# A change to a kernel

A Trainium2 kernel in raw Bass. Each change is traced through the code before it is run; then its result is given, and at the end why.

## The inputs

From the reference program:

~~~python
kernel_name = 'mk_early_fusion_d1_tok_img256_r4_b49295'
~~~

The reference program's inputs, by name, type and shape:

~~~text
x: float32 [8, 64, 56, 56]
txt: float32 [8, 128, 64]
L0_tok_W1: float32 [576, 64]
L0_tok_b1: float32 [64]
L0_tok_W2: float32 [64, 576]
L0_tok_b2: float32 [576]
L0_tok_W3: float32 [576, 64]
L0_tok_b3: float32 [64]
L0_attn_Wq: float32 [64, 64]
L0_attn_Wk: float32 [32, 64]
L0_attn_Wv: float32 [32, 64]
L0_attn_Wo: float32 [64, 64]
L0_ffn_attention_mask: float32 [8, 1, 1, 1024]
L0_ffn_wr: float32 [64, 1]
L0_ffn_br: float32 [1]
L0_ffn_w1: float32 [64, 256]
L0_ffn_b1: float32 [256]
L0_ffn_w2: float32 [256, 64]
L0_ffn_b2: float32 [64]
~~~

## The kernel

This version passes the check below. Parts that the changes do not touch are left out, as marked.

~~~python
from contextlib import ExitStack
import concourse.bass as bass
from concourse import mybir
ALU = mybir.AluOpType
ACT = mybir.ActivationFunctionType
F32 = mybir.dt.float32
BF16 = mybir.dt.bfloat16
U32 = mybir.dt.uint32
AX_X = mybir.AxisListType.X
P = 128
TILE = 512
B, C, H, W = 8, 64, 56, 56
IMG = H * W
TXT = 128
S = IMG + TXT
NH, KV, HD = 8, 4, 8
GROUPS = 2
GH = NH // GROUPS
GKV = KV // GROUPS
KB = -(-S // P)
QB = TILE // P
Q_TILES = [(0, TILE // 2)] + [(t0, min(TILE, S - t0)) for t0 in range(TILE // 2, S, TILE)]
QT = len(Q_TILES)
VW = 32
HEAD_ROWS = 6 * HD
HALF = 64
MAX_PARTS = 2
MASKS = 5
Q_TERM = (0, 0, 0, 1, 1, 2)
K_TERM = (0, 1, 2, 0, 1, 0)
P_RING = 3
S_RING = 3
M_RING = 2
O_RING = 4
AHEAD = 6
STEP_B = 2
PAIRS = B // 2
KS = 3
SHIFTS = KS * KS
UNITS_T = 2 * KS
TEXT_AT = 3
PH, PW = H + 2, W + 2
IMG_ROWS = 8
CT = IMG_ROWS * W
CTILES = H // IMG_ROWS
PARTS = 3
TERMS = len(Q_TERM)
VB = 8
V_PARTS = -(-KB // VB)
EPS = 1e-5
GATE_RING = 4
# ... lines 52 to 57 stand in the diff
TILES = [(t0, min(TILE, S - t0)) for t0 in range(0, S, TILE)]
ALL_TILES = [(q, t0, w) for q in range(PAIRS) for t0, w in TILES]
def tokens(nc, x, txt, conv_w, conv_b, proj_w, tables, h0_out, q_terms, k_terms, v_blocks):
    w1p, w1b, w2p, w2b, w3p, w3b = conv_w
    b1, b2, b3 = conv_b
    wq, wq_turned, wk, wk_turned, wv = proj_w
    centre, mean, cos, sin, identity = tables
    with ExitStack() as ctx:
        def sbuf(name, shape, dt=F32):
            return ctx.enter_context(nc.sbuf_tensor(name, shape, dt))
        def psum(name, shape):
            return ctx.enter_context(nc.psum_tensor(name, shape, F32))
        def sem(name):
            return ctx.enter_context(nc.semaphore(name))
        x_both = sbuf("x_both", [P, PH, PW])
        x_taps = sbuf("x_taps", [P, 2, PH, PW])
        txt_in = sbuf("txt_in", [TXT, P])
        w1p_sb = sbuf("w1p_sb", [P, KS, C])
        w1b_sb = sbuf("w1b_sb", [P, KS, P])
        w2p_sb = sbuf("w2p_sb", [P, KS, P])
        w2b_sb = sbuf("w2b_sb", [P, KS, P])
        w3p_sb = sbuf("w3p_sb", [P, KS, C])
        w3b_sb = sbuf("w3b_sb", [P, KS, P])
        wq_sb = sbuf("wq_sb", [P, 2, P])
        wk_sb = sbuf("wk_sb", [P, 2, C])
        wv_sb = sbuf("wv_sb", [P, C])
        b1_sb = sbuf("b1_sb", [P, 1])
        b2_sb = sbuf("b2_sb", [P, UNITS_T])
        b3_sb = sbuf("b3_sb", [P, 1])
        centre_sb = sbuf("centre_sb", [P, P])
        mean_sb = sbuf("mean_sb", [P, P])
        ident_sb = sbuf("ident_sb", [P, P])
        cos_sb = sbuf("cos_sb", [P, S])
        sin_sb = sbuf("sin_sb", [P, S])
        h1 = sbuf("h1", [P, 2, CT])
        gate = sbuf("gate", [P, GATE_RING, CT])
        gated = sbuf("gated", [P, GATE_RING, CT])
        h0 = sbuf("h0", [P, S])
        square = sbuf("square", [P, CT])
        std = sbuf("std", [P, CT])
        rstd = sbuf("rstd", [P, CT])
        eps_sb = sbuf("eps_sb", [P, 1])
        normed = sbuf("normed", [P, S])
        rot = sbuf("rot", [P, 4, CT])
        full = sbuf("full", [P, 2, CT])
        rest = sbuf("rest", [P, 2, CT])
        q_st = sbuf("q_st", [P, 2, PARTS, CT], BF16)
        k_st = sbuf("k_st", [C, 2, PARTS, CT], BF16)
        v_st = sbuf("v_st", [P, 2, GROUPS, KB, GKV, VW])
        hidden_ps = psum("hidden_ps", [P, TILE])
        gate_ps = psum("gate_ps", [P, 2, TILE])
        token_ps = psum("token_ps", [P, TILE])
        norm_ps = psum("norm_ps", [P, 2, TILE])
        proj_ps = psum("proj_ps", [P, 2, TILE])
        w1_loaded = sem("hidden_weights_loaded")
        w2_loaded = sem("gate_weights_loaded")
        w3_loaded = sem("token_weights_loaded")
        norm_loaded = sem("centre_and_mean_loaded")
        proj_loaded = sem("projection_weights_loaded")
        ident_loaded = sem("identity_loaded")
        tables_loaded = sem("rotary_tables_loaded")
        txt_loaded = sem("text_loaded")
        piece_loaded = [sem(f"rows{n}_loaded") for n in range(CTILES)]
        values_set = sem("value_ones_set")
        hidden_ready = sem("hidden_ready")
        h1_ready = sem("h1_ready")
        gate_ready = sem("gate_ready")
        sigmoid_ready = sem("sigmoid_ready")
        gated_ready = sem("gated_ready")
        gated_used = sem("gated_used")
        token_ready = sem("token_ready")
        h0_ready = sem("h0_ready")
        h0_stored = [sem(f"h0_{n}_stored") for n in range(CTILES + 1)]
        centred = sem("centred")
        squared = sem("squared")
        var_ready = sem("var_ready")
        eps_set = sem("eps_set")
        std_ready = sem("std_ready")
        rstd_ready = sem("rstd_ready")
        normed_ready = sem("normed_ready")
# ... lines 138 to 199 left out
        slot_of = {op: n for n, op in enumerate(slots)}
# ... lines 201 to 216 left out
        def store_parts(sp, m):
            pair, t0, w, _ = POST[m]
            for part, ready in enumerate((high_ready, mid_ready, low_ready)):
# ... lines 220 to 260 left out
        def value_products(pe, n_tile):
            for pair, v in values_at(n_tile):
                n = slot_of[("v", pair, v)]
                pe.wait_ge(proj_used, n - 1)
                for i, kb in enumerate(V_GROUPS[v]):
# ... lines 266 to 269 left out
        def activation_stage(act, m, stage):
# ... lines 271 to 284 left out
            else:
                if m >= 2 and stage == 2:
                    act.wait_ge(parts_stored[m % 2], 16 * 2 * TERMS * (m // 2))
                for i, (rows, st) in enumerate(((P, q_st), (C, k_st))):
# ... lines 289 to 291 left out
        def vector_stage(dve, m, stage):
            _, t0, w, _ = POST[m]
            if stage == 1:
# ... lines 295 to 297 left out
                nc.vector.tensor_tensor(normed[:, t0:t0 + w], norm_ps[:, 0, 0:w], rstd[:, 0:w],
                                        ALU.mult).then_inc(normed_ready, 1)
            else:
# ... lines 301 to 303 left out
                for turned, table in enumerate((cos_sb, sin_sb)):
# ... lines 305 to 308 left out
                    nc.vector.tensor_tensor(rot[0:rows, 2 * (stage - 2) + turned, 0:w],
                                            proj_ps[0:rows, n % 2, 0:w], table[0:rows, t0:t0 + w],
                                            ALU.mult).then_inc(proj_used, 1)
# ... lines 312 to 334 left out
        def sum_and_rest(pool, m):
            _, t0, w, _ = POST[m]
            for i, rows in enumerate((P, C)):
# ... lines 338 to 341 left out
                nc.gpsimd.tensor_tensor(full[0:rows, i, 0:w], rot[0:rows, 2 * i, 0:w],
                                        rot[0:rows, 2 * i + 1, 0:w], ALU.add).then_inc(full_ready, 1)
            for i, (rows, st) in enumerate(((P, q_st), (C, k_st))):
# ... lines 345 to 351 left out
            for i, (rows, st) in enumerate(((P, q_st), (C, k_st))):
# ... lines 353 to 355 left out
        with nc.Block(no_gpsimd_drain=True) as block:
# ... lines 357 to 532 left out
            def _(dve):
                def take_up(idx, t0, w, pair):
# ... lines 535 to 539 left out
                    else:
                        nc.vector.tensor_scalar(h0[:, t0:t0 + w], token_ps[:, 0:w], b3_sb[:], None,
                                                ALU.add).then_inc(h0_ready, 1)
# ... lines 543 to 546 left out
                def gating(n, s):
# ... lines 548 to 556 left out
                    nc.vector.tensor_tensor(gated[:, g % GATE_RING].rearrange("p (h w) -> p h w", h=IMG_ROWS),
                                            gate[:, g % GATE_RING].rearrange("p (h w) -> p h w", h=IMG_ROWS),
                                            taps, ALU.mult).then_inc(gated_ready, 1)
# ... lines 560 to 588 left out
def attention(nc, q_terms, k_terms, v_blocks, masks, heads_out):
    with ExitStack() as ctx:
        def sbuf(name, shape, dt):
            return ctx.enter_context(nc.sbuf_tensor(name, shape, dt))
        def sem(name):
            return ctx.enter_context(nc.semaphore(name))
# ... lines 595 to 606 left out
        scores = ctx.enter_context(nc.psum_tensor("scores", [P, S_RING, TILE], F32))
        max_scores = ctx.enter_context(nc.psum_tensor("max_scores", [P, M_RING, GKV, TILE], F32))
        out_acc = ctx.enter_context(nc.psum_tensor("out_acc", [P, TILE], F32))
# ... lines 610 to 673 left out
        STEPS = [(u, j) for u, (g, t) in enumerate(UNITS) for j in range(-(-(begin[t] + width[t]) // P))]
        DIAGONAL = [k for k, (u, j) in enumerate(STEPS) if j * P >= begin[UNITS[u][1]]]
        first_step = [min(k for k, (v, j) in enumerate(STEPS) if v == u) for u in range(NU)] + [len(STEPS)]
# ... lines 677 to 699 left out
        for u in range(AHEAD, LAST):
            n = len(MAX_OPS[u])
            start = place[u] - place[AHEAD]
            timed += [(start + (complete[u] - start) * (m + 1) / n, op) for m, op in enumerate(MAX_OPS[u])]
# ... lines 704 to 751 left out
        def maximum_reductions(dve, order, base):
            slot_of = {op: n for n, op in enumerate(order)}
            chained = [0]
            def link(ins):
                chained[0] += 1
                ins.then_inc(chain, 1)
                dve.wait_ge(chain, chained[0])
            for n, op in enumerate(order):
# ... lines 760 to 786 left out
                counts = [key_chunks(t, i) for i in range(blocks)]
                for c in sorted(set(counts)):
                    i, k = counts.index(c), counts.count(c)
                    link(nc.vector.tensor_reduce(row_max[:, u % 2, i:i + k],
# ... lines 791 to 793 left out
                link(nc.vector.tensor_copy(high, row_max[:, u % 2, 0:blocks]))
# ... lines 795 to 811 left out
        with nc.Block(no_gpsimd_drain=True) as block:
            @block.tensor
            def _(pe):
                for n, op in enumerate(first_order):
# ... lines 816 to 830 left out
        with nc.Fori(0, B // STEP_B) as step:
            with nc.Block(no_gpsimd_drain=True) as block:
                @block.sync
                def _(sp):
                    def store(u):
                        g, t = UNITS[u]
                        sp.wait_ge(o_copied, u + 1)
                        for s in range(GH):
                            head = g * GH + 2 * (s % GKV) + s // GKV
                            sp.dma_start(heads_out[STEP_B * step + u // BU, head][:, begin[t]:begin[t] + width[t]],
                                         out_sb[VW * s:VW * s + HD + 1, u % O_RING, 0:width[t]]).then_inc(o_stored[u % O_RING], 16)
                    def reload(u):
                        g, t = UNITS[u]
                        sp.wait_ge(s_ready, GH * first_step[u + 1])
                        load_queries(sp, (STEP_B * step + u // BU + 1) & (B - 1), g, t,
                                     unit_loaded[u] if u < len(unit_loaded) else next_loaded)
                    load_keys(sp, STEP_B * step + 1, 1, keys_loaded[1])
                    for _, kind, u in transfers:
# ... lines 849 to 853 left out
                        if (kind, u) == (1, BU - 1):
                            sp.wait_ge(p_used, first_step[BU])
                            load_keys(sp, (STEP_B * step + STEP_B) & (B - 1), 0, keys_loaded[0])
# ... lines 857 to 865 left out
                def _(pool):
                    for k in DIAGONAL:
# ... lines 868 to 870 left out
                        for p in range(2):
                            pool.wait_ge(p_ready, GH * k + GKV * (p + 1))
                            block_probs = probs[0:keys, k % P_RING, GKV * p:GKV * (p + 1), o:o + keys]
                            nc.gpsimd.affine_select(block_probs, block_probs, [[0, GKV], [1, keys]], ALU.is_ge, 0.0,
                                                    base=0, channel_multiplier=-1).then_inc(p_masked, 1)
                @block.scalar
                def _(act):
# ... lines 878 to 883 left out
                    for k, (u, j) in enumerate(STEPS):
# ... lines 885 to 889 left out
                        for s in range(GH):
                            act.wait_ge(s_ready, GH * k + s + 1)
                            nc.scalar.activation(probs[0:keys, k % P_RING, s, o:width[t]],
                                                 scores[0:keys, (GH * k + s) % S_RING, o:width[t]], ACT.Exp,
                                                 scale=float(HD) ** -0.5).then_inc(p_ready, 1)
# ... lines 895 to 970 left out
def inverse_sums(nc, heads_out, inverse):
    with ExitStack() as ctx:
        sums = ctx.enter_context(nc.sbuf_tensor("sums", [P, B, NH * S // P], F32))
        inv = ctx.enter_context(nc.sbuf_tensor("inv", [P, B, NH * S // P], F32))
        loaded = [ctx.enter_context(nc.semaphore(f"sums{b}_loaded")) for b in range(B)]
        done = ctx.enter_context(nc.semaphore("sums_inverted"))
        stored = ctx.enter_context(nc.semaphore("inverses_stored"))
        with nc.Block(no_gpsimd_drain=True) as block:
            @block.sync
            def _(sp):
                per = P // NH
                for b in range(B):
                    sp.dma_start(sums[:, b, :], heads_out[b, :, HD].rearrange("h (c n) -> h c n", c=per)).then_inc(loaded[b], 16)
# ... lines 984 to 988 left out
            def _(dve):
                for b in range(B):
                    dve.wait_ge(loaded[b], 16)
                    nc.vector.reciprocal(inv[:, b], sums[:, b]).then_inc(done, 1)
def second_half(nc, heads_out, inverse, h0_in, wo, wr, br, tables, ff_w, ff_b, y_all, total_all, weights_out):
# ... lines 994 to 996 left out
    with ExitStack() as ctx:
        def sbuf(name, shape, dt=F32):
            return ctx.enter_context(nc.sbuf_tensor(name, shape, dt))
        def psum(name, shape):
            return ctx.enter_context(nc.psum_tensor(name, shape, F32))
        def sem(name):
            return ctx.enter_context(nc.semaphore(name))
# ... lines 1004 to 1032 left out
        loaded = [sem(f"tile_loaded{n}") for n in range(RING)]
# ... lines 1034 to 1052 left out
        def tile_in(m):
            return m % RING, loaded[m % RING], 16 * 3 * (m // RING + 1)
        with nc.Block(no_gpsimd_drain=True) as block:
            @block.sync
            def _(sp):
                def load(m):
# ... lines 1059 to 1064 left out
                    sp.dma_start(heads[:, r, 0:w], two[:, 0:HD, t0:t0 + w]).then_inc(loaded[r], 16)
                    ones = inverse[2 * q:2 * q + 2].rearrange("b h s -> (b h) s")[:, None, t0:t0 + w]
                    sp.dma_start(inv[:, r, 0:w], ones.to_broadcast([2 * NH, HD, w])).then_inc(loaded[r], 16)
                    sp.dma_start(h0[:, r, 0:w], h0_in[q][:, t0:t0 + w]).then_inc(loaded[r], 16)
# ... lines 1069 to 1077 left out
                for m, (q, t0, w) in enumerate(ALL_TILES):
# ... lines 1079 to 1170 left out
                    for e in range(2):
                        act.wait_ge(hidden_ready, 4 * m + 2 * half + e + 1)
                        if m >= 2:
                            act.wait_ge(y_ready, m - 1)
                        nc.scalar.activation(hidden[:, m % 2, half, e, 0:w], hidden_ps[:, e, 0:w], ACT.Gelu_apprx_tanh,
                                             bias=b1_sb[:, half:half + 1]).then_inc(gelu_ready, 1)
                act.wait_ge(const_in, 16 * CONSTS)
                act.wait_ge(eps_set, 1)
                squares(0)
                for m in range(NT + 1):
                    if m < NT:
                        deviation(m)
                    if m >= 1:
                        gelu(m - 1, 0)
                    if m + 1 < NT:
                        squares(m + 1)
                    if m >= 1:
                        gelu(m - 1, 1)
            @block.gpsimd
            def _(pool):
                def multiply(m):
                    w = ALL_TILES[m][2]
                    r, landed, count = tile_in(m)
                    pool.wait_ge(landed, count)
                    if m >= 2:
                        pool.wait_ge(proj_ready, m - 1)
                    nc.gpsimd.tensor_tensor(attn[:, m % 2, 0:w], heads[:, r, 0:w], inv[:, r, 0:w],
                                            ALU.mult).then_inc(attn_ready, 1)
                def add(m):
                    q, t0, w = ALL_TILES[m]
                    pool.wait_ge(normed_ready, m + 1)
                    nc.gpsimd.tensor_tensor(total_all[:, q, t0:t0 + w], normed[:, m % RING, 0:w], h2[:, m % RING, 0:w],
                                            ALU.add).then_inc(total_ready, 1)
                multiply(0)
                multiply(1)
                for m in range(NT):
                    if m + 2 < NT:
                        multiply(m + 2)
                    if m >= 1:
                        add(m - 1)
                add(NT - 1)
            @block.vector
            def _(dve):
                def residual(m):
                    w = ALL_TILES[m][2]
                    dve.wait_ge(proj_ready, m + 1)
                    r, landed, count = tile_in(m)
                    dve.wait_ge(landed, count)
                    if m >= RING:
                        dve.wait_ge(total_ready, m - RING + 1)
                        dve.wait_ge(centred, m - RING + 1)
                    nc.vector.tensor_tensor(h2[:, r, 0:w], proj_ps[:, 0:w], h0[:, r, 0:w], ALU.add).then_inc(h2_ready, 1)
                def take_up(m):
                    q, t0, w = ALL_TILES[m]
                    dve.wait_ge(y_ready, m + 1)
                    nc.vector.tensor_scalar(y_all[:, q, t0:t0 + w], y_ps[:, 0:w], b2_sb[:], None, ALU.add).then_inc(y_set, 1)
                def weigh(m):
                    w = ALL_TILES[m][2]
                    dve.wait_ge(router_ready, m + 1)
                    if m >= RING:
                        dve.wait_ge(router_out[m % RING], 16 * (m // RING))
                    nc.vector.tensor_scalar(router[:, m % RING, 0:w], router_ps[:, 0:w], br_sb[:], None, ALU.add).then_inc(router_set, 1)
                nc.vector.memset(eps_sb[:], EPS).then_inc(eps_set, 1)
                dve.wait_ge(const_in, 16 * CONSTS)
                residual(0)
                residual(1)
                for m in range(NT + 2):
                    if m < NT:
                        w = ALL_TILES[m][2]
                        dve.wait_ge(std_ready, m + 1)
                        nc.vector.reciprocal(rstd[:, m % 2, 0:w], std[:, m % 2, 0:w]).then_inc(rstd_ready, 1)
                        dve.wait_ge(rstd_ready, m + 1)
                        if m >= RING:
                            dve.wait_ge(router_ready, m - RING + 1)
                            dve.wait_ge(total_ready, m - RING + 1)
                        nc.vector.tensor_tensor(normed[:, m % RING, 0:w], centred_ps[:, m % 2, 0:w], rstd[:, m % 2, 0:w],
                                                ALU.mult).then_inc(normed_ready, 1)
                    if m + 2 < NT:
                        residual(m + 2)
                    if m >= 2:
# ... lines 1251 to 1257 stand in the diff
        def sem(name):
            return ctx.enter_context(nc.semaphore(name))
        I32 = mybir.dt.int32
        w = sbuf("weights", [P, SPAN])
        v = sbuf("signed_weights", [P, SPAN])
        ones_block = sbuf("batch_sum_sb", [P, P])
        before_block = sbuf("batch_before_sb", [P, P])
        flags = sbuf("flags", [P, SPAN])
        equal = sbuf("equal", [P, SPAN])
        above = sbuf("above", [P, SPAN])
# ... lines 1268 to 1305 stand in the diff
            def _(dve):
                steps = [0]
                def link(ins):
                    steps[0] += 1
                    ins.then_inc(chain, 1)
# ... lines 1311 to 1336 stand in the diff
                                                    op0=ALU.is_le, op1=ALU.mult))
                link(nc.vector.tensor_tensor(above[:], above[:], flags[:], ALU.add))
                nc.vector.tensor_tensor(chosen[:], w[:], above[:], ALU.mult).then_inc(counted, 1)
def apply_chosen(nc, y_all, total_all, chosen_in, identity, out):
    with ExitStack() as ctx:
        def sbuf(name, shape, dt=F32):
            return ctx.enter_context(nc.sbuf_tensor(name, shape, dt))
        def sem(name):
            return ctx.enter_context(nc.semaphore(name))
        ident_sb = sbuf("ident3_sb", [P, P])
        chosen = sbuf("chosen3", [P, PAIRS, S])
        scaled = sbuf("scaled3", [P, 2, TILE])
        final = sbuf("final3", [P, 2, TILE])
        turned = sbuf("turned3", [P, RING, 2, RUN, C])
        turned_ps = ctx.enter_context(nc.psum_tensor("turned3_ps", [P, 4, RUN, P], F32))
        ident_in = sem("ident3_loaded")
        loaded = [sem(f"chosen{n}_loaded") for n in range(2 * PAIRS)]
        scaled_ready = sem("scaled_ready")
        final_ready = sem("final_ready")
        turned_ready = sem("turned3_ready")
        turned_set = sem("turned3_set")
        stored = [sem(f"out3_{r}_stored") for r in range(RING)]
        NT = len(ALL_TILES)
        def stored_by(m, r):
            return 16 * 2 * len(range(r, m, RING))
        MIDDLE = 4 * TILE
        with nc.Block(no_gpsimd_drain=True) as block:
            @block.sync
            def _(sp):
                for q in range(PAIRS):
                    for part, (a, b) in enumerate(((0, MIDDLE), (MIDDLE, S))):
                        for e in range(2):
                            row = chosen_in[2 * q + e:2 * q + e + 1, a:b]
                            sp.dma_start(chosen[e * C:(e + 1) * C, q, a:b],
                                         row.to_broadcast([C, b - a])).then_inc(loaded[2 * q + part], 16)
                    if q == 0:
                        sp.dma_start(ident_sb[:], identity).then_inc(ident_in, 16)
                for m, (q, t0, w) in enumerate(ALL_TILES):
                    r = m % RING
                    sp.wait_ge(turned_set, m + 1)
                    for e in range(2):
                        sp.dma_start(out[2 * q + e, t0:t0 + w].rearrange("(p k) c -> p (k c)", k=RUN),
                                     turned[0:w // RUN, r, e].rearrange("p k c -> p (k c)")).then_inc(stored[r], 16)
                for r in range(RING):
                    sp.wait_ge(stored[r], stored_by(NT, r))
            @block.vector
            def _(dve):
                for m, (q, t0, w) in enumerate(ALL_TILES):
                    dve.wait_ge(loaded[2 * q + (t0 >= MIDDLE)], 16 * 2)
                    nc.vector.tensor_tensor(scaled[:, m % 2, 0:w], y_all[:, q, t0:t0 + w], chosen[:, q, t0:t0 + w],
                                            ALU.mult).then_inc(scaled_ready, 1)
                    dve.wait_ge(scaled_ready, m + 1)
                    if m >= 2:
                        dve.wait_ge(turned_ready, m - 1)
                    nc.vector.tensor_tensor(final[:, m % 2, 0:w], scaled[:, m % 2, 0:w], total_all[:, q, t0:t0 + w],
                                            ALU.add).then_inc(final_ready, 1)
            @block.tensor
            def _(pe):
                pe.wait_ge(ident_in, 16)
                for m, (q, t0, w) in enumerate(ALL_TILES):
                    pe.wait_ge(final_ready, m + 1)
                    if m >= 4:
                        pe.wait_ge(turned_set, m - 3)
                    for k in range(RUN):
                        last = nc.tensor.transpose(turned_ps[0:w // RUN, m % 4, k], final[:, m % 2, k:w:RUN], ident_sb[:])
                    last.then_inc(turned_ready, 1)
            @block.scalar
            def _(act):
                for m, (q, t0, w) in enumerate(ALL_TILES):
                    r = m % RING
                    act.wait_ge(turned_ready, m + 1)
                    if m >= RING:
                        act.wait_ge(stored[r], stored_by(m, r))
                    rows = w // RUN
                    nc.scalar.copy(turned[0:rows, r].rearrange("p e k c -> p k e c"),
                                   turned_ps[0:rows, m % 4].rearrange("p k (e c) -> p k e c", e=2)).then_inc(turned_set, 1)
def program(nc, a, out):
    def scratch(name, shape, dt=F32):
        return nc.dram_tensor(name, shape, dt, kind="Internal").ap()
    h0 = scratch("h0_dram", (PAIRS, P, S))
    q_terms = scratch("q_terms_dram", (B, NH, HEAD_ROWS, S), BF16)
    k_terms = scratch("k_terms_dram", (B, KV, HEAD_ROWS, S), BF16)
    v_blocks = scratch("v_blocks_dram", (B, GROUPS, P, KB * GKV * VW))
    heads = scratch("heads_dram", (B, NH, HD + 1, S))
    inverse = scratch("inverse_dram", (B, NH, S))
    weights = scratch("weights_dram", (B, S))
    chosen = scratch("chosen_dram", (B, S))
    tokens(nc, a["x"], a["txt"], (a["w1p"], a["w1b"], a["w2p"], a["w2b"], a["w3p"], a["w3b"]),
           (a["b1"], a["b2"], a["b3"]),
           (a["wq"], a["wq_turned"], a["wk"], a["wk_turned"], a["wv"]),
           (a["centre"], a["mean"], a["cos"], a["sin"], a["identity"]), h0, q_terms, k_terms, v_blocks)
    attention(nc, q_terms, k_terms, v_blocks, a["masks"], heads)
    inverse_sums(nc, heads, inverse)
# ... lines 1430 to 1436 stand in the diff
    def two(w):
        k, m = w.shape
        o = np.zeros((2 * k, 2 * m), w.dtype)
        o[:k, :m] = w
        o[k:, m:] = w
        return o
    def taps_in(w):
        return np.ascontiguousarray(np.stack([np.concatenate([w[:, KS * r], w[:, KS * r + 1]], 0) for r in range(KS)], 1).reshape(P, KS * C))
    def taps_out(w):
        rows = np.stack([np.concatenate([w[:, KS * r], w[:, KS * r + 1]], 1) for r in range(KS)], 1).reshape(C, KS * P)
        return np.concatenate([rows, rows], 0)
    def third_tap(w):
        return np.ascontiguousarray(np.stack([two(w[:, KS * r + 2]) for r in range(KS)], 1).reshape(P, KS * P))
    def both_halves(rows):
        return np.concatenate([rows, rows], 0)
    def both(b):
        return np.ascontiguousarray(np.concatenate([b.reshape(C, -1)] * 2, 0))
    turn = np.arange(NH * HD).reshape(NH, 2, HD // 2)[:, ::-1].reshape(NH * HD)
    wq, wk, wv = i["L0_attn_Wq"], i["L0_attn_Wk"], i["L0_attn_Wv"]
    inv_freq = (1.0 / 10000.0 ** (np.arange(0, HD, 2, dtype=np.float32) / np.float32(HD))).astype(np.float32)
    angle = np.outer(np.arange(S, dtype=np.float32), inv_freq).astype(np.float32)
    angle = np.concatenate([angle, angle], -1)
    sign = np.where(np.arange(HD) < HD // 2, -1, 1).astype(np.float32)
    mean = two(np.full((C, C), 1 / C, np.float32))
    w1, w3 = (i[n].reshape(C, SHIFTS, C) for n in ("L0_tok_W1", "L0_tok_W3"))
    w2 = i["L0_tok_W2"].reshape(C, C, SHIFTS).transpose(0, 2, 1)
    b2 = i["L0_tok_b2"].reshape(C, SHIFTS)
    x_rows = np.zeros((B * C, PH * PW + 4), np.float32)
    x_rows[:, :PH * PW] = np.pad(i["x"], ((0, 0), (0, 0), (1, 1), (1, 1))).reshape(B * C, PH * PW)
    x_rows = x_rows.reshape(PAIRS, P, PH * PW + 4)
    at = np.arange(P)
    after = np.where(at[:, None] > at[None, :], -3e38, 0).astype(np.float32)
    same = at[:, None] // ROWS_PER_BATCH == at[None, :] // ROWS_PER_BATCH
    return {
        "x": x_rows,
        "txt": i["txt"].reshape(PAIRS, 2, TXT, C),
        "w1p": taps_in(w1), "w1b": third_tap(w1),
        "w2p": taps_out(w2), "w2b": third_tap(w2),
        "w3p": taps_in(w3), "w3b": third_tap(w3),
        "b1": both(i["L0_tok_b1"]),
        "b2": np.ascontiguousarray(np.concatenate(
            [np.concatenate([b2[:, 0::KS], b2[:, 1::KS]], 0), np.concatenate([b2[:, 2::KS]] * 2, 0)], 1)),
        "b3": both(i["L0_tok_b3"]),
        "wq": two(wq.T),
        "wq_turned": two(wq[turn].T),
        "wk": two(wk.T),
        "wk_turned": two(wk[turn[:KV * HD]].T),
        "wv": two(wv.T),
        "wo": two(i["L0_attn_Wo"].T),
        "wr": two(i["L0_ffn_wr"]),
        "br": np.concatenate([i["L0_ffn_br"].reshape(1, 1)] * 2, 0),
        "ff_w1": np.concatenate([i["L0_ffn_w1"]] * 2, 0),
        "ff_w2": np.ascontiguousarray(i["L0_ffn_w2"].reshape(2, P, C).transpose(1, 0, 2).reshape(P, 2 * C)),
        "ff_b1": np.ascontiguousarray(i["L0_ffn_b1"].reshape(2, P).T),
        "ff_b2": both(i["L0_ffn_b2"]),
        "centre": np.eye(P, dtype=np.float32) - mean,
        "mean": mean,
        "cos": np.ascontiguousarray(np.tile(np.cos(angle).T, (P // HD, 1))),
        "sin": np.ascontiguousarray(np.tile((np.sin(angle) * sign).T, (P // HD, 1))),
        "identity": np.eye(P, dtype=np.float32),
# ... lines 1497 to 1502 stand in the diff
def kernel(**inputs):
    import numpy as np
    import concourse.bacc as bacc
    from concourse.bass_utils import run_bass_kernel_spmd
    nc = bacc.Bacc("TRN2", target_bir_lowering=False, num_devices=1)
    arrays, aps = {}, {}
    for name, array in arranged({k: np.asarray(v) for k, v in inputs.items()}).items():
        arrays["in_" + name] = np.ascontiguousarray(array)
        aps[name] = nc.dram_tensor("in_" + name, array.shape, mybir.dt.from_np(array.dtype), kind="ExternalInput").ap()
    out = nc.dram_tensor("out_0", (B, S, C), F32, kind="ExternalOutput").ap()
    program(nc, aps, out)
    r = run_bass_kernel_spmd(nc, [arrays], core_ids=[0])
    return r.results[0]["out_0"]
~~~

## The check

Each version is built for the chip and then run in the instruction-level simulator with its race detector on. The run must end, and the outputs must be finite and agree with the reference within bounds. A version can fail by a data race, a semaphore race, a deadlock, NaN or inf, wrong values, a read of memory that it has not written, or a refusal by the build. The simulator fills memory that was never written with NaN and refuses most reads of bytes that still belong to an earlier tile.

## Change 1, to the kernel above

~~~diff
--- before.py
+++ after.py
@@ -52,6 +52,9 @@
 TOP = S // 2 - 1
 ROWS_PER_BATCH = P // B
 SPAN = S // ROWS_PER_BATCH
+BITS, DIGIT = 31, 3
+DIGITS = [(max(0, top - DIGIT), min(DIGIT, top)) for top in range(BITS, 0, -DIGIT)]
+WAYS = (1 << DIGIT) - 1
 FF = 4 * C
 RING = 4
 RUN = TILE // P
@@ -1251,7 +1254,7 @@
                         take_up(m - 2)
                     if 1 <= m <= NT:
                         weigh(m - 1)
-def select(nc, weights_in, batch_sum, batch_before, chosen_out):
+def select(nc, weights_in, batch_sum, batch_before, digit_steps, chosen_out):
     with ExitStack() as ctx:
         def sbuf(name, shape, dt=F32):
             return ctx.enter_context(nc.sbuf_tensor(name, shape, dt))
@@ -1268,38 +1271,43 @@
         rank = sbuf("rank", [P, SPAN])
         zeros = sbuf("zeros", [P, SPAN])
         chosen = sbuf("chosen", [P, SPAN])
-        count = sbuf("count", [P, 2])
+        count = sbuf("count", [P, WAYS])
         level = sbuf("level", [P, 1], I32)
-        trial = sbuf("trial", [P, 1], I32)
-        keep = sbuf("keep", [P, 1], I32)
+        steps_sb = sbuf("digit_steps_sb", [P, len(DIGITS), WAYS], I32)
+        trial = sbuf("trial", [P, WAYS], I32)
+        kept = sbuf("kept", [P, WAYS])
+        digit = sbuf("digit", [P, 1])
+        step = sbuf("digit_step", [P, 1], I32)
         positive = sbuf("positive", [P, 1])
         sign = sbuf("sign", [P, 1])
         wanted = sbuf("wanted", [P, 1])
         threshold = sbuf("threshold", [P, 1])
         room = sbuf("room", [P, 1])
-        count_ps = ctx.enter_context(nc.psum_tensor("count_ps", [P, 2], F32))
+        count_ps = ctx.enter_context(nc.psum_tensor("count_ps", [P, WAYS], F32))
         loaded = sem("weights_in")
         chain = sem("select_steps")
         counted = sem("counted")
         summed = sem("summed")
         stored = sem("chosen_stored")
-        BITS = 31
+        ROUNDS = len(DIGITS)
         with nc.Block(no_gpsimd_drain=True) as block:
             @block.sync
             def _(sp):
                 sp.dma_start(w[:], weights_in.rearrange("b (c n) -> (b c) n", c=ROWS_PER_BATCH)).then_inc(loaded, 16)
                 sp.dma_start(ones_block[:], batch_sum).then_inc(loaded, 16)
                 sp.dma_start(before_block[:], batch_before).then_inc(loaded, 16)
-                sp.wait_ge(counted, BITS + 3)
+                sp.dma_start(steps_sb[:].rearrange("p r k -> p (r k)"), digit_steps).then_inc(loaded, 16)
+                sp.wait_ge(counted, ROUNDS + 3)
                 sp.dma_start(chosen_out.rearrange("b (c n) -> (b c) n", c=ROWS_PER_BATCH), chosen[:]).then_inc(stored, 16)
                 sp.wait_ge(stored, 16)
             @block.tensor
             def _(pe):
-                pe.wait_ge(loaded, 48)
-                for n in range(BITS + 1):
+                pe.wait_ge(loaded, 64)
+                for n in range(ROUNDS + 1):
+                    ways = 1 if n == 0 else (1 << DIGITS[n - 1][1]) - 1
                     pe.wait_ge(counted, n + 1)
-                    nc.tensor.matmul(count_ps[:, 0:1], ones_block[:], count[:, 0:1], start=True, stop=True).then_inc(summed, 1)
-                pe.wait_ge(counted, BITS + 2)
+                    nc.tensor.matmul(count_ps[:, 0:ways], ones_block[:], count[:, 0:ways], start=True, stop=True).then_inc(summed, 1)
+                pe.wait_ge(counted, ROUNDS + 2)
                 nc.tensor.matmul(count_ps[:, 0:1], ones_block[:], count[:, 0:1], start=True, stop=True)
                 nc.tensor.matmul(count_ps[:, 1:2], before_block[:], count[:, 1:2], start=True, stop=True).then_inc(summed, 1)
             @block.vector
@@ -1311,26 +1319,32 @@
                     dve.wait_ge(chain, steps[0])
                 link(nc.vector.memset(level[:], 0))
                 link(nc.vector.memset(zeros[:], 0.0))
-                dve.wait_ge(loaded, 48)
+                dve.wait_ge(loaded, 64)
                 nc.vector.tensor_scalar(flags[:], w[:], 0.0, 0.0, ALU.is_ge, ALU.add, accum_out=count[:, 0:1]).then_inc(counted, 1)
                 dve.wait_ge(summed, 1)
                 link(nc.vector.tensor_scalar(positive[:], count_ps[:, 0:1], float(TOP), None, ALU.is_ge))
                 link(nc.vector.tensor_scalar(sign[:], positive[:], 2.0, -1.0, ALU.mult, ALU.add))
                 link(nc.vector.tensor_scalar(wanted[:], positive[:], float(2 * TOP - S - 1), float(S - TOP + 1), ALU.mult, ALU.add))
                 link(nc.vector.tensor_scalar(v[:], w[:], sign[:], None, ALU.mult))
-                for n in range(BITS):
-                    link(nc.vector.tensor_scalar(trial[:], level[:], 1 << (BITS - 1 - n), None, ALU.bitwise_or))
-                    nc.vector.tensor_scalar(flags[:], v[:], trial[:].bitcast(F32), 0.0, ALU.is_ge, ALU.add,
-                                            accum_out=count[:, 0:1]).then_inc(counted, 1)
+                for n, (shift, bits) in enumerate(DIGITS):
+                    ways = (1 << bits) - 1
+                    link(nc.vector.tensor_tensor(trial[:, 0:ways], steps_sb[:, n, 0:ways], level[:].to_broadcast([P, ways]),
+                                                 ALU.bitwise_or))
+                    for k in range(ways):
+                        counts = nc.vector.tensor_scalar(flags[:], v[:], trial[:, k:k + 1].bitcast(F32), 0.0, ALU.is_ge, ALU.add,
+                                                         accum_out=count[:, k:k + 1])
+                    counts.then_inc(counted, 1)
                     dve.wait_ge(summed, n + 2)
-                    link(nc.vector.tensor_scalar(keep[:], count_ps[:, 0:1], wanted[:], None, ALU.is_ge))
-                    link(nc.vector.copy_predicated(level[:], keep[:], trial[:]))
+                    link(nc.vector.tensor_scalar(kept[:, 0:ways], count_ps[:, 0:ways], wanted[:], 0.0, ALU.is_ge, ALU.add,
+                                                 accum_out=digit[:]))
+                    link(nc.vector.tensor_scalar(step[:], digit[:], float(1 << shift), None, ALU.mult))
+                    link(nc.vector.tensor_tensor(level[:], level[:], step[:], ALU.bitwise_or))
                 link(nc.vector.tensor_scalar(threshold[:], level[:].bitcast(F32), sign[:], None, ALU.mult))
                 link(nc.vector.tensor_scalar(equal[:], w[:], threshold[:], None, ALU.is_equal))
                 link(nc.vector.tensor_scalar(above[:], w[:], threshold[:], 0.0, ALU.is_gt, ALU.add, accum_out=count[:, 0:1]))
                 link(nc.vector.tensor_tensor_scan(rank[:], equal[:], zeros[:], 0.0, ALU.add, ALU.add))
                 nc.vector.tensor_copy(count[:, 1:2], rank[:, SPAN - 1:SPAN]).then_inc(counted, 1)
-                dve.wait_ge(summed, BITS + 2)
+                dve.wait_ge(summed, ROUNDS + 2)
                 link(nc.vector.tensor_scalar(room[:], count_ps[:, 0:1], -1.0, float(TOP), ALU.mult, ALU.add))
                 link(nc.vector.tensor_tensor(room[:], room[:], count_ps[:, 1:2], ALU.subtract))
                 link(nc.vector.scalar_tensor_tensor(out=flags[:], in0=rank[:], scalar=room[:], in1=equal[:],
@@ -1430,7 +1444,7 @@
     with nc.sbuf_tensor("y_all", [P, PAIRS, S], F32) as y_all, nc.sbuf_tensor("total_all", [P, PAIRS, S], F32) as total_all:
         second_half(nc, heads, inverse, h0, a["wo"], a["wr"], a["br"], (a["centre"], a["mean"]),
                     (a["ff_w1"], a["ff_w2"]), (a["ff_b1"], a["ff_b2"]), y_all, total_all, weights)
-        select(nc, weights, a["batch_sum"], a["batch_before"], chosen)
+        select(nc, weights, a["batch_sum"], a["batch_before"], a["digit_steps"], chosen)
         apply_chosen(nc, y_all, total_all, chosen, a["identity"], out)
 def arranged(i):
     import numpy as np
@@ -1497,6 +1511,8 @@
         "masks": np.stack([np.eye(P, dtype=np.float32), both_halves(np.eye(P, dtype=np.float32)[:HALF]),
                            both_halves(after.T[:HALF]), both_halves(np.eye(P, dtype=np.float32)[HALF:]),
                            both_halves(after.T[HALF:])]),
+        "digit_steps": np.tile(np.array([[(k + 1) << shift if k + 1 < 1 << bits else 0 for k in range(WAYS)] for shift, bits in DIGITS],
+                                        np.int32).reshape(1, -1), (P, 1)),
         "batch_sum": same.astype(np.float32),
         "batch_before": (same & (at[:, None] < at[None, :])).astype(np.float32),
     }
~~~

### Trace

1. Hunks in order.
 - Constants `BITS, DIGIT = 31, 3`, `DIGITS` and `WAYS` are added.
 - `select` takes a new argument `digit_steps`.
 - `count` and `count_ps` widen from 2 columns to `WAYS`. `keep` goes. `steps_sb`, a wider `trial`, `kept`, `digit` and `step` arrive.
 - sync gets a fourth DMA on `loaded` and waits for `ROUNDS + 3`.
 - PE waits for 64, runs `ROUNDS + 1` matmuls of `ways` columns, then the final pair.
 - DVE replaces 31 binary trials by digit rounds of `ways` counts each, with `digit`, `step` and an OR into `level`.
 - `program` passes `a["digit_steps"]`, and `arranged` builds it.

2. Constants. `range(31, 0, -3)` gives tops 31, 28, 25, ..., 4, 1. The pairs are (28,3), (25,3), ..., (1,3), (0,1), which is 11 rounds. Bits covered: 30..28, 27..25, ..., 3..1, then 0. All 31 bits appear once. `WAYS` is 7.

3. The table. `(k + 1) << shift if k + 1 < 1 << bits else 0` parses with the shift binding tighter than the comparison. Round 0 gives 1<<28 up to 7<<28 = 1879048192, below 2147483648, so int32 holds it. Round 10 gives 1 and then six zeros. The flat size is 11·7 = 77, tiled to (128, 77). The destination `steps_sb[:].rearrange("p r k -> p (r k)")` is also [128, 77] int32, so the shapes and dtypes agree. The key in `arranged` is `"digit_steps"`, the name `program` reads.

4. Loading. Four DMAs add 16 each to `loaded`. DVE and PE both `wait_ge(loaded, 64)`. That is the complete total, so no partial mixture of increments can meet it. The DMA rule in the Trainium skill's DMA page, that only the full count means landed data, is kept. `steps_sb` is read only after that wait.

5. Semaphore counts. `counted`: 1 from the sign count, 11 from the rounds (12), 1 from `tensor_copy(count[:, 1:2], ...)` (13), 1 from `chosen` (14). PE waits n + 1 for n = 0..11, thus 1..12, then `ROUNDS + 2` = 13. sync waits 14. `summed`: 12 loop matmuls, then one from the final pair, 13. DVE waits 1, then n + 2 = 2..12, then 13. Each wait has its producer and there is no cycle.

6. PE widths. For n = 0, `ways` is 1. For n = 1, `DIGITS[0][1]` is 3, so 7. For n = 6 it is 7. For n = 11, `DIGITS[10][1]` is 1, so 1. DVE in round n-1 writes the same number of columns of `count`. Does a matmul read an unwritten column? No: round 0 fills 0..6 first. `count_ps[:, 0:ways]` is at most 28 bytes, within one bank, and `kept` reads exactly the columns just written.

7. Reuse of `count` and `count_ps`. Could round n + 1 overwrite `count` while PE reads it? DVE has passed `wait_ge(summed, n + 2)` by then, the matmul's completion. Could PE write `count_ps` under the `kept` read? PE's next matmul waits for the next `counted`, issued after `kept` has been linked. The bank is never touched by both at once.

8. The unlinked run. In round 0 the code issues seven `nc.vector.tensor_scalar(flags[:], v[:], trial[:, k:k + 1]...)`, and only the last gets `counts.then_inc(counted, 1)`. Two questions arise.
 - Does `counted` cover columns 0..5? They were written by earlier instructions of the same engine. The Trainium skill's VectorE page says the queue is strict FIFO with the pipeline draining before the next op starts. The last op's completion therefore follows the earlier ones' writes, column k being put out before op k+1 goes through.
 - Do the seven writes to `flags` conflict? Nothing reads `flags` in the loop. They are write-after-write on one in-order datapath over the same access pattern. The stale case which that page measures is a read after a write, and none exists between these ops: `trial` and `v` were linked, and `count` columns are disjoint. The next reader of `flags` comes after `scalar_tensor_tensor` rewrites it.
 A detector that demanded a wait even for in-order writes would object here; no printed line shows two such unlinked DVE writes, so some doubt remains.

9. RAW inside a round. `trial` is linked before the counts. `kept` with `accum_out=digit[:]` is linked, `step` reads `digit` after the chain wait, the OR into `level` is linked, and the next `trial` reads `level` after it. Writing `trial` anew follows the counts through `summed`.

10. Arithmetic of the digit. Counts of `v >= trial_k` fall as k rises, so the number of kept ways equals the greatest digit whose count reaches `wanted`. Then `step = digit * 2^shift`: 7·2^28 has three significant bits, exact in fp32 and in int32. The ALU being fp32 does no harm. `level | step` is bitwise on int32, exact in raw-bit mode. `digit` 0 gives step 0 and leaves `level`.

11. NaN trials. A trial whose bits 30..23 are all ones needs a top digit of 7 in `level`, meaning enough values at or above 0x70000000, about 1.6e29. Weights from a router do not reach that. Round 0 trials are finite at most 0x70000000. Low trials may be subnormal only if `level` stays near zero, as in the binary version.

12. Operand legality.
 - `tensor_tensor` OR takes two SBUF int32 inputs, both from partition 0, the second broadcast with step 0 over `ways`. Dim 0 still steps one row.
 - `kept` has a single PSUM tensor input and an SBUF pointer scalar plus an immediate, the mixture the counts use.
 - `step` reads fp32 and writes int32; the old `keep` likewise wrote int32 from fp32.
 - `accum_out=digit[:]` is fp32, so no low-precision accumulation.
 - `trial[:, k:k + 1].bitcast(F32)` keeps the element size and 4-byte alignment.

13. The tail. `threshold` reads `level` after the last link. `above` writes `count[:, 0:1]` after `summed` reached 12. The final matmuls write columns 0 and 1 with `start=True`; the second clears bits but not column 0's data, and nothing accumulates on it. `BITS` and `keep` have no remaining use inside `select`. Space grows by a few hundred bytes per partition.

14. Weighing. No count, shape or value disagrees. The riskiest new access is PE's read of `count[:, 0:ways]` and the repeated `flags` write behind a single increment; `counts.then_inc(counted, 1)` on the last op of the in-order engine closes it. The forecast is a pass, with a data race as the next most likely result.

Verdict before the run: it passes the check (chance of passing: 80 in 100).

### Result

The version failed with a data race.

~~~text
RaceCondition: Single-core race (core 0)
WRITE(flags) without proper synchronization with prior op WRITE(flags) which is DVE instruction #4402, but this WRITE is only synchronized with DVE instructions through #4401.
Prior Instruction I-26764 : DVE TensorScalarPtr wait:S[select_steps]>=7 out=[dt.float32@flags_set:[[204, 128], [1, 204]], dt.float32@count_set:[[7, 128], [1, 1]]] in=[dt.float32@signed_weights_set:[[204, 128], [1, 204]], dt.float32@trial_set:[[7, 128], [1, 1]], 0] op0=AluOpType.is_ge reverse0=False op1=AluOpType.add reverse1=False apply_transpose=False is_tensor_scalar_addr=False is_scalar_tensor_tensor=False is_tensor_tensor_scan=False negate_second_output=False 
Current Instruction I-26765 : DVE TensorScalarPtr out=[dt.float32@flags_set:[[204, 128], [1, 204]], dt.float32@count_set+1:[[7, 128], [1, 1]]] in=[dt.float32@signed_weights_set:[[204, 128], [1, 204]], dt.float32@trial_set+1:[[7, 128], [1, 1]], 0] op0=AluOpType.is_ge reverse0=False op1=AluOpType.add reverse1=False apply_transpose=False is_tensor_scalar_addr=False is_scalar_tensor_tensor=False is_tensor_tensor_scan=False negate_second_output=False 
~~~

## Trying a fix

The message names two writes of `flags`. The prior one, DVE #4402 (I-26764), writes `count_set` column 0 behind `select_steps` >= 7: two memsets, four links before the loop and the round's `trial`. The current one, I-26765, writes column 1, has no wait, and is synchronized only through #4401. Both come from `for k in range(ways)`, the line that set it off; only the last count increments `counted`. Step 8 saw the pair but let queue order stand for completion. That leaves `count` columns 0 to 5 uncovered for PE as well. A repair can order every count before the next and before `counted`. Separate `flags` buffers would cure only the first, so each count but the last is linked, which does both.

~~~diff
--- before.py
+++ after.py
@@ -1334,4 +1334,6 @@
                         counts = nc.vector.tensor_scalar(flags[:], v[:], trial[:, k:k + 1].bitcast(F32), 0.0, ALU.is_ge, ALU.add,
                                                          accum_out=count[:, k:k + 1])
+                        if k + 1 < ways:
+                            link(counts)
                     counts.then_inc(counted, 1)
                     dve.wait_ge(summed, n + 2)
~~~

Each count now waits for its predecessor on `chain`, so writes of `flags` are ordered and the last count's `counted` covers all columns PE reads. `counted` and `summed` totals stay at 14 and 13; `link` numbers its own waits, and the round with one way adds none. No buffer grows. The remaining risk is a second fault in the digit arithmetic or the int32 broadcast OR, hidden by the early stop, but both traced clean. Chance of passing: 90 in 100.

The patched version passed the check.

The patch cures the fault for the check, by ordering all the `flags` writes; the patched version was not run on a chip. It gives up issuing a round's counts back to back: ten rounds gain six waits each. That "`count` columns 0 to 5" were "uncovered for PE as well" is not borne out: the message concerns writes of `flags`, and `apply_chosen`, on the tensor engine, already signals four transposes through `last.then_inc(turned_ready, 1)` alone. So "Separate `flags` buffers would cure only the first" is not borne out either: with them, no two counts of a round would write the same bytes, and the message names no other fault.

## Why change 1 failed

The deciding rule comes from the message: two DVE writes of the same bytes need proper synchronization between them, such as a wait or an explicit drain. Before the change, each binary trial wrote `flags` once, and `dve.wait_ge(summed, n + 2)` and the links stood before the next write.

Nothing reads `flags` between the new writes, and `scalar_tensor_tensor` rewrites it later, so their order cannot alter a result.

On a chip. Only the checker objects to this; by the code and the pages no harm to the result on a chip follows (not run).

The trace in hindsight. Step 8 found the exact place, asked "Do the seven writes to `flags` conflict?" and closed it wrongly with "They are write-after-write on one in-order datapath over the same access pattern." The VectorE page of the Trainium skill calls the drain a start-to-start gap, not a data-visibility fence, and adds that a next op which is not held starts earlier. Step 8 therefore misreports that page when it has the pipeline draining before every next op, and the strict FIFO it credits to that page is stated elsewhere in the skill.

The printed code showed what was missing: `link` increments `chain` and waits after each DVE op passed to it, and the new inner loop had no such wait between counts.

Step 8's other claim, that the last op's completion covers columns 0..5, rests on the same inference. The message does not contradict it, and the patched version does not test it, because there each earlier count is linked. Step 14 repeated the false closure by naming `counts.then_inc(counted, 1)` as the closing line, though it follows all the writes. Its ranking of a data race as next most likely was right.

To carry over. When one DVE instruction per round becomes several, check every output, discarded elementwise results included: with this checker, two DVE writes of the same bytes need between them a wait that covers the first or an explicit drain, even though the engine takes its instructions in order. Writes to disjoint columns of one buffer, such as those of `count`, are not what the message names.
